# A change to a kernel

A Trainium2 kernel in Tile for eight cores. Each change is traced through the code before it is run; then its result is given, and at the end why.

## The reference

~~~python
import numpy as np
import jax
import jax.numpy as jnp
def _softmax(x, axis=-1):
    return jax.nn.softmax(x, axis=axis)
def _gelu(x):
    return jax.nn.gelu(x, approximate=True)
def _silu(x):
    return jax.nn.silu(x)
def _sigmoid(x):
    return jax.nn.sigmoid(x)
def _layernorm(x, axis=-1, eps=1e-5):
    m = jnp.mean(x, axis=axis, keepdims=True)
    v = jnp.var(x, axis=axis, keepdims=True)
    return (x - m) / jnp.sqrt(v + eps)
def _scatter_add(tgt, idx, src, axis=0):
    return tgt.at[idx].add(src)
def _segment_sum(src, seg, n):
    return jax.ops.segment_sum(src, seg, n)
kernel_name = 'mk_rec_standalone_d1_rec_9885f0'
def setup_float32(seed: int = 0):
    np.random.seed(seed)
    _w = jnp.asarray
    def _rec_inputs():
        import jax
        import jax.numpy as jnp
        _rk = jax.random.key(0)
        r_inputs = -8.4926e-05 + 0.999906 * jax.random.normal(jax.random.fold_in(_rk, 1), (4096, 201, 64), jnp.float32)
        return r_inputs
    r_inputs = _rec_inputs()
    def _L0_rec_setup():
        import jax, jax.numpy as jnp
        import numpy as np
        BN_EPS = 0.001
        NEG_SLOPE = 0.0003
        def _bn(x, gamma, beta, mean, var):
            return (x - mean) * jax.lax.rsqrt(var + BN_EPS) * gamma + beta
        key = jax.random.key(0)
        ks = jax.random.split(key, 24)
        B, T, D = (4096, 200, 64)
        s = lambda fan_in: 1.0 / np.sqrt(fan_in)
        return {'inputs': jax.random.normal(ks[0], (B, T + 1, D), dtype=jnp.float32), 'att_bn_gamma': jax.random.uniform(ks[1], (3 * D,), dtype=jnp.float32, minval=0.5, maxval=1.5), 'att_bn_beta': jax.random.normal(ks[2], (3 * D,), dtype=jnp.float32) * 0.1, 'att_bn_mean': jax.random.normal(ks[3], (3 * D,), dtype=jnp.float32) * 0.1, 'att_bn_var': jax.random.uniform(ks[4], (3 * D,), dtype=jnp.float32, minval=0.5, maxval=1.5), 'att_W1': jax.random.normal(ks[5], (3 * D, 128), dtype=jnp.float32) * s(3 * D), 'att_b1': jnp.zeros((128,), jnp.float32), 'att_W2': jax.random.normal(ks[6], (128, 64), dtype=jnp.float32) * s(128), 'att_b2': jnp.zeros((64,), jnp.float32), 'att_W3': jax.random.normal(ks[7], (64, 1), dtype=jnp.float32) * s(64), 'att_b3': jnp.zeros((1,), jnp.float32), 'din_bn_gamma': jax.random.uniform(ks[8], (2 * D,), dtype=jnp.float32, minval=0.5, maxval=1.5), 'din_bn_beta': jax.random.normal(ks[9], (2 * D,), dtype=jnp.float32) * 0.1, 'din_bn_mean': jax.random.normal(ks[10], (2 * D,), dtype=jnp.float32) * 0.1, 'din_bn_var': jax.random.uniform(ks[11], (2 * D,), dtype=jnp.float32, minval=0.5, maxval=1.5), 'din_W1': jax.random.normal(ks[12], (2 * D, 200), dtype=jnp.float32) * s(2 * D), 'din_b1': jnp.zeros((200,), jnp.float32), 'din_W2': jax.random.normal(ks[13], (200, 80), dtype=jnp.float32) * s(200), 'din_b2': jnp.zeros((80,), jnp.float32), 'f_W': jax.random.normal(ks[14], (80, 1), dtype=jnp.float32) * s(80), 'f_b': jnp.zeros((1,), jnp.float32)}
    _L0_rec_all = _L0_rec_setup()
    _L0_rec_in = {k: v for k, v in _L0_rec_all.items() if k in ('att_bn_gamma', 'att_bn_beta', 'att_bn_mean', 'att_bn_var', 'att_W1', 'att_b1', 'att_W2', 'att_b2', 'att_W3', 'att_b3', 'din_bn_gamma', 'din_bn_beta', 'din_bn_mean', 'din_bn_var', 'din_W1', 'din_b1', 'din_W2', 'din_b2', 'f_W', 'f_b', )}
    del _L0_rec_all
    return {
        "r_inputs": r_inputs,
        "L0_rec_att_bn_gamma": _L0_rec_in["att_bn_gamma"],
        "L0_rec_att_bn_beta": _L0_rec_in["att_bn_beta"],
        "L0_rec_att_bn_mean": _L0_rec_in["att_bn_mean"],
        "L0_rec_att_bn_var": _L0_rec_in["att_bn_var"],
        "L0_rec_att_W1": _L0_rec_in["att_W1"],
        "L0_rec_att_b1": _L0_rec_in["att_b1"],
        "L0_rec_att_W2": _L0_rec_in["att_W2"],
        "L0_rec_att_b2": _L0_rec_in["att_b2"],
        "L0_rec_att_W3": _L0_rec_in["att_W3"],
        "L0_rec_att_b3": _L0_rec_in["att_b3"],
        "L0_rec_din_bn_gamma": _L0_rec_in["din_bn_gamma"],
        "L0_rec_din_bn_beta": _L0_rec_in["din_bn_beta"],
        "L0_rec_din_bn_mean": _L0_rec_in["din_bn_mean"],
        "L0_rec_din_bn_var": _L0_rec_in["din_bn_var"],
        "L0_rec_din_W1": _L0_rec_in["din_W1"],
        "L0_rec_din_b1": _L0_rec_in["din_b1"],
        "L0_rec_din_W2": _L0_rec_in["din_W2"],
        "L0_rec_din_b2": _L0_rec_in["din_b2"],
        "L0_rec_f_W": _L0_rec_in["f_W"],
        "L0_rec_f_b": _L0_rec_in["f_b"],
    }
def reference_float32(r_inputs, L0_rec_att_bn_gamma, L0_rec_att_bn_beta, L0_rec_att_bn_mean, L0_rec_att_bn_var, L0_rec_att_W1, L0_rec_att_b1, L0_rec_att_W2, L0_rec_att_b2, L0_rec_att_W3, L0_rec_att_b3, L0_rec_din_bn_gamma, L0_rec_din_bn_beta, L0_rec_din_bn_mean, L0_rec_din_bn_var, L0_rec_din_W1, L0_rec_din_b1, L0_rec_din_W2, L0_rec_din_b2, L0_rec_f_W, L0_rec_f_b):
    import jax
    import jax.numpy as jnp
    def _L0_rec_ref(inputs, att_bn_gamma, att_bn_beta, att_bn_mean, att_bn_var, att_W1, att_b1, att_W2, att_b2, att_W3, att_b3, din_bn_gamma, din_bn_beta, din_bn_mean, din_bn_var, din_W1, din_b1, din_W2, din_b2, f_W, f_b):
        import jax, jax.numpy as jnp
        import numpy as np
        BN_EPS = 0.001
        NEG_SLOPE = 0.0003
        def _bn(x, gamma, beta, mean, var):
            return (x - mean) * jax.lax.rsqrt(var + BN_EPS) * gamma + beta
        user_click = inputs[:, :-1, :]
        news = inputs[:, -1, :]
        sub = news[:, None, :] - user_click
        news_b = jnp.broadcast_to(news[:, None, :], user_click.shape)
        emb = jnp.concatenate([user_click, sub, news_b], axis=-1)
        h = _bn(emb, att_bn_gamma, att_bn_beta, att_bn_mean, att_bn_var)
        h = jax.nn.relu(jnp.einsum('btf,fh->bth', h, att_W1) + att_b1)
        h = jax.nn.relu(jnp.einsum('bth,hk->btk', h, att_W2) + att_b2)
        ai = jax.nn.sigmoid(jnp.einsum('btk,ko->bto', h, att_W3) + att_b3)
        user = jnp.sum(ai * user_click, axis=1)
        x = jnp.concatenate([user, news], axis=-1)
        x = _bn(x, din_bn_gamma, din_bn_beta, din_bn_mean, din_bn_var)
        x = x @ din_W1 + din_b1
        x = jnp.where(x > 0, x, NEG_SLOPE * x)
        x = x @ din_W2 + din_b2
        x = jnp.where(x > 0, x, NEG_SLOPE * x)
        y = jax.nn.sigmoid(x @ f_W + f_b)
        return y
    y = _L0_rec_ref(r_inputs, L0_rec_att_bn_gamma, L0_rec_att_bn_beta, L0_rec_att_bn_mean, L0_rec_att_bn_var, L0_rec_att_W1, L0_rec_att_b1, L0_rec_att_W2, L0_rec_att_b2, L0_rec_att_W3, L0_rec_att_b3, L0_rec_din_bn_gamma, L0_rec_din_bn_beta, L0_rec_din_bn_mean, L0_rec_din_bn_var, L0_rec_din_W1, L0_rec_din_b1, L0_rec_din_W2, L0_rec_din_b2, L0_rec_f_W, L0_rec_f_b)
    return y
_drawn_inputs = setup_float32
def setup_float32(seed=0):
    import zlib
    import numpy as np
    out = dict(_drawn_inputs(seed))
    spreads = {'L0_rec_att_b1': (0.0, 0.582),
     'L0_rec_att_b2': (0.0, 0.524),
     'L0_rec_din_b1': (0.0, 0.505),
     'L0_rec_din_b2': (0.0, 0.576)}
    factors = {'L0_rec_att_bn_beta': 3.948,
     'L0_rec_att_bn_mean': 2.919,
     'L0_rec_din_bn_beta': 4.758,
     'L0_rec_din_bn_mean': 3.979}
    for name, (base, spread) in spreads.items():
        noise = np.random.default_rng([zlib.crc32(name.encode()), seed]).standard_normal(out[name].shape)
        drawn = base * np.exp(spread * noise) if base else spread * noise
        out[name] = jnp.asarray(drawn.astype(out[name].dtype))
    for name, factor in factors.items():
        out[name] = (out[name] * factor).astype(out[name].dtype)
    return out
def setup_inputs():
    return {k: jnp.asarray(v).astype(jnp.bfloat16) for k, v in setup_float32(0).items()}
def reference(**inputs):
    out = reference_float32(**{k: v.astype(jnp.float32) for k, v in inputs.items()})
    return jax.tree.map(lambda v: v.astype(jnp.bfloat16), out)
~~~

## The kernel

This version passes the check below.

~~~python
from contextlib import ExitStack
import concourse.tile as tile
from concourse import bass, mybir
from concourse import dve_ops
BF = mybir.dt.bfloat16
F32 = mybir.dt.float32
ALU = mybir.AluOpType
ACTF = mybir.ActivationFunctionType
ENG = mybir.EngineType
NB = 512
BLK = 32
NBLK = NB // BLK
SL = 50
IB = 25
NI = NBLK * IB
CH = 4
NCH = NI // CH
G = 2
EPS = 0.001
SLOPE = 0.0003
XTB = 7
BIG = 3.4028234663852886e38
def input_shard_spec():
    return {"r_inputs": (("core_a", "core_b", "hbm"), None, None)}
def col(v):
    return v.rearrange("(p o) -> p o", o=1)
def kernel(tc, ins, outs):
    nc = tc.nc
    x = ins["r_inputs"]
    P = {k[len("L0_rec_"):]: v for k, v in ins.items() if k != "r_inputs"}
    out = outs[0]
    with ExitStack() as es:
        es.enter_context(nc.allow_non_contiguous_dma(reason="small parameter vectors"))
        es.enter_context(nc.allow_low_precision(reason="bf16 activations"))
        cst = es.enter_context(tc.sbuf_pool(name="cst", bufs=1))
        xnp = es.enter_context(tc.sbuf_pool(name="xn", bufs=10))
        xtp = es.enter_context(tc.sbuf_pool(name="xt", bufs=XTB))
        h1p = es.enter_context(tc.sbuf_pool(name="h1", bufs=3))
        h2p = es.enter_context(tc.sbuf_pool(name="h2", bufs=9))
        aip = es.enter_context(tc.sbuf_pool(name="ai", bufs=2))
        map_ = es.enter_context(tc.sbuf_pool(name="ma", bufs=3))
        psp = es.enter_context(tc.psum_pool(name="psp", bufs=1))
        pa = [psp.tile([128, 512], F32, name=f"pa{r}") for r in range(2)]
        pb = psp.tile([128, 2, 512], F32, name="pb")
        p2 = [psp.tile([128, 512], F32, name=f"p2{q}") for q in range(2)]
        zw = psp.tile([128, 512], F32, name="zw")
        px = psp.tile([128, 512], F32, name="px")
        es.enter_context(tc.manual_schedule(engines={ENG.PE, ENG.Activation, ENG.DVE, ENG.Pool}))
        xn, xt = [None] * NBLK, [None] * NBLK
        def xsrc(k):
            return x[k * BLK:(k + 1) * BLK, 0:200, :].rearrange("b (j s) d -> b j (s d)", j=4)
        def load(k):
            xn[k] = xnp.tile([128, SL * 64], BF, name="xn")
            nc.sync.dma_start(out=xn[k][:], in_=xsrc(k))
        def flip(k):
            xt[k] = xtp.tile([128, IB, 128], BF, name="xt")
            nc.sync.dma_start_transpose(out=xt[k][:], in_=xn[k][:])
        def row(v):
            return v.rearrange("(o p) -> o p", o=1)
        def twice(v):
            return v.unsqueeze(0).to_broadcast([2] + list(v.shape))
        cuts = [0, 8, 16, IB]
        pieces = list(zip(cuts, cuts[1:]))
        xn0 = [cst.tile([128, b - a, 128], BF, name=f"xn0{a}") for a, b in pieces]
        xt0 = [cst.tile([128, b - a, 128], BF, name=f"xt0{a}") for a, b in pieces]
        def load0(q):
            a, b = pieces[q]
            nc.sync.dma_start(out=xn0[q][:].rearrange("p i q -> p (i q)"), in_=xsrc(0)[:, :, a * 128:b * 128])
        vgv = cst.tile([2, 192], BF, name="vgv")
        vbm = cst.tile([2, 192], BF, name="vbm")
        w1 = cst.tile([128, 3, 128], BF, name="w1")
        news = cst.tile([128, 4, 64], BF, name="news")
        b1 = cst.tile([65, 128], BF, name="b1")
        nc.scalar.dma_start(out=vgv[1:2, :], in_=row(P["att_bn_var"]))
        nc.gpsimd.dma_start(out=vgv[0:1, :], in_=row(P["att_bn_gamma"]))
        load0(0)
        for r in range(2):
            (nc.scalar if r else nc.sync).dma_start(out=w1[r * 64:(r + 1) * 64],
                                                    in_=P["att_W1"].rearrange("(c p) h -> p c h", p=64))
        nc.gpsimd.dma_start(out=vbm[0:1, :], in_=row(P["att_bn_beta"]))
        nc.gpsimd.dma_start(out=vbm[1:2, :], in_=row(P["att_bn_mean"]))
        load0(1)
        nc.sync.dma_start(out=news[:], in_=x[:, 200, :].rearrange("(n p) d -> p n d", p=128))
        load0(2)
        nc.scalar.preload_act_table_set("sigmoid_and_others")
        for k in range(1, XTB):
            load(k)
            if k > 1:
                flip(k - 1)
        ident = cst.tile([128, 128], BF, name="ident")
        nc.vector.memset(ident[:], 1.0)
        nc.gpsimd.affine_select(out=ident[:], in_=ident[:], compare_op=ALU.is_equal, fill=0.0, base=0,
                                pattern=[[-1, 128]], channel_multiplier=1)
        nc.gpsimd.dma_start(out=b1[64:65, :], in_=row(P["att_b1"]))
        half = cst.tile([128, 3], F32, name="half")
        nc.vector.memset(half[:], -0.5)
        mask = cst.tile([128, BLK], BF, name="mask")
        nc.vector.memset(mask[:], 1.0)
        newst = cst.tile([65, NB + BLK], BF, name="newst")
        nc.vector.memset(newst[0:64, NB:NB + BLK], 0.0)
        nc.vector.memset(newst[64:65, :], 1.0)
        def flip0(q, parts):
            o = 0
            for bank, n, copy in parts:
                pt = bank[:].bitcast(BF).rearrange("p (i q) -> p i q", q=128)
                for i in range(n):
                    nc.tensor.transpose(pt[:, i, :], xn0[q][:, o + i, :], ident[:])
                copy(out=xt0[q][:, o:o + n, :], in_=pt[:, 0:n, :])
                o += n
        pv = zw[:, 0:64].bitcast(BF)
        av = [cst.tile([128, 3, 2], F32, name=f"av{q}") for q in range(2)]
        def columns(v, q):
            for c in range(3):
                for r in range(2):
                    nc.tensor.transpose(pv[r * 64:(r + 1) * 64, 6 * q + 2 * c:6 * q + 2 * c + 2],
                                        v[:, c * 64:(c + 1) * 64], ident[0:2, 0:2])
            nc.vector.tensor_copy(out=av[q][:], in_=pv[:, 6 * q:6 * q + 6].rearrange("p (c q) -> p c q", q=2))
        columns(vgv, 0)
        ve = cst.tile([128, 3], F32, name="ve")
        nc.vector.tensor_scalar(out=ve[:], in0=av[0][:, :, 1], scalar1=EPS, scalar2=None, op0=ALU.add)
        rs_ = [cst.tile([128, 2], F32, name="rs0"), cst.tile([128, 1], F32, name="rs1")]
        nc.gpsimd.tensor_tensor(out=rs_[0][:], in0=ve[:, 0:2], in1=half[:, 0:2], op=ALU.pow)
        nc.gpsimd.tensor_tensor(out=rs_[1][:], in0=ve[:, 2:3], in1=half[:, 2:3], op=ALU.pow)
        flip0(0, [(px, 8, nc.scalar.copy)])
        wg = cst.tile([128, 2, 128], F32, name="wg")
        for c in (1, 0):
            nc.vector.tensor_scalar(out=wg[:, c, :], in0=w1[:, c, :], scalar1=av[0][:, c, 0:1], scalar2=None,
                                    op0=ALU.mult)
        columns(vbm, 1)
        tb = cst.tile([128, 128], F32, name="tb")
        nc.vector.tensor_scalar(out=tb[:], in0=wg[:, 1, :], scalar1=rs_[0][:, 1:2], scalar2=None, op0=ALU.mult)
        aw = cst.tile([128, 128], BF, name="aw")
        nc.vector.scalar_tensor_tensor(out=aw[:], in0=wg[:, 0, :], scalar=rs_[0][:, 0:1], in1=tb[:],
                                       op0=ALU.mult, op1=ALU.subtract)
        sc = cst.tile([64, 3], F32, name="sc")
        nc.vector.tensor_mul(out=sc[:, 0:2], in0=rs_[0][0:64, :], in1=av[0][0:64, 0:2, 0])
        nc.vector.tensor_mul(out=sc[:, 2:3], in0=rs_[1][0:64, :], in1=av[0][0:64, 2:3, 0])
        bw = cst.tile([65, 128], BF, name="bw")
        sh = cst.tile([64, 3], F32, name="sh")
        shb = cst.tile([64, 3], BF, name="shb")
        nc.vector.tensor_mul(out=sh[:], in0=sc[:], in1=av[1][0:64, :, 1])
        nc.vector.tensor_sub(out=shb[:], in0=av[1][0:64, :, 0], in1=sh[:])
        nc.vector.scalar_tensor_tensor(out=bw[0:64, :], in0=w1[0:64, 2, :], scalar=sc[:, 2:3], in1=tb[0:64, :],
                                       op0=ALU.mult, op1=ALU.add)
        i32 = cst.tile([128, 32], BF, name="i32")
        nc.gpsimd.tensor_add(out=i32[:], in0=ident[:, 0:32], in1=ident[:, 64:96])
        ind = cst.tile([128, CH, 32, 4], BF, name="ind")
        for i in range(CH):
            nc.gpsimd.tensor_copy(out=ind[:, i, :, :], in_=i32[:].unsqueeze(2).to_broadcast([128, 32, 4]))
        flip0(1, [(p2[1], 8, nc.vector.tensor_copy)])
        pn = p2[0][0:64, 0:256].bitcast(BF)
        for n in range(4):
            nc.tensor.transpose(pn[:, n * 128:(n + 1) * 128], news[:, n, :], ident[:])
        nc.scalar.copy(out=newst[0:64, 0:NB], in_=pn)
        w2 = cst.tile([128, 64], BF, name="w2")
        b2 = cst.tile([128, 1], BF, name="b2")
        w3 = cst.tile([128, 2], BF, name="w3")
        b3 = cst.tile([128, 1], BF, name="b3")
        nc.gpsimd.dma_start(out=w2[:], in_=P["att_W2"][:, :])
        for r in range(2):
            nc.gpsimd.dma_start(out=b2[r * 64:(r + 1) * 64, :], in_=col(P["att_b2"]))
        nc.gpsimd.memset(w3[:], 0.0)
        for r in range(2):
            nc.gpsimd.dma_start(out=w3[r * 64:(r + 1) * 64, r:r + 1], in_=P["att_W3"][:, :])
        nc.gpsimd.dma_start(out=b3[:], in_=P["att_b3"].rearrange("(o q) -> o q", o=1).to_broadcast([128, 1]))
        nc.gpsimd.affine_select(out=mask[:], in_=mask[:], compare_op=ALU.is_ge, fill=0.0, base=0,
                                pattern=[[-4, BLK]], channel_multiplier=1)
        nc.gpsimd.affine_select(out=mask[:], in_=mask[:], compare_op=ALU.is_ge, fill=0.0, base=3,
                                pattern=[[4, BLK]], channel_multiplier=-1)
        b2f = cst.tile([128, 1], F32, name="b2f")
        nc.gpsimd.tensor_copy(out=b2f[:], in_=b2[:])
        b3f = cst.tile([128, 1], F32, name="b3f")
        nc.gpsimd.tensor_copy(out=b3f[:], in_=b3[:])
        CCG = ((0, 1), (1, 4), (4, 10), (10, 16))
        ccx = [cst.tile([128, b - a, BLK * 4], F32, name=f"ccx{a}") for a, b in CCG]
        ce = [cst.tile([128, 4, 128], BF, name=f"ce{q}") for q in range(4)]
        pc = zw
        def cc_of(k):
            q = [q for q, (a, b) in enumerate(CCG) if a <= k < b][0]
            return ccx[q][:, k - CCG[q][0], :]
        def batch_part():
            for c in range(3):
                nc.tensor.matmul(p2[0][64:65, 256:384], shb[:, c:c + 1], w1[0:64, c, :], start=c == 0, stop=c == 2)
            nc.vector.tensor_add(out=bw[64:65, :], in0=p2[0][64:65, 256:384], in1=b1[64:65, :])
            nc.tensor.matmul(pc[:], bw[:], newst[:, 0:NB], start=True, stop=True)
            spread(0, nc.vector.tensor_copy)
        def spread(q, copy):
            a, b = CCG[q]
            copy(out=ccx[q][:].rearrange("h k (b j) -> h (k b) j", j=4),
                 in_=pc[:, a * BLK:b * BLK].unsqueeze(2).to_broadcast([128, (b - a) * BLK, 4]))
        def by_rows(q, copy):
            for k in range(4 * q, 4 * q + 4):
                for r in range(2):
                    nc.tensor.matmul(px[r * 64:(r + 1) * 64, (k - 4 * q) * 128:(k - 4 * q + 1) * 128],
                                     newst[:, k * BLK:k * BLK + 64], bw[:], start=True, stop=True)
            copy(out=ce[q][:].rearrange("p k h -> p (k h)"), in_=px[:])
        dv = cst.tile([64, 4, 2], BF, name="dv")
        d1 = cst.tile([64, 2, 200], BF, name="d1")
        db1 = cst.tile([65, 200], BF, name="db1")
        d2 = [cst.tile([101, 2, 80], BF, name=f"d2{q}") for q in range(2)]
        fw = [cst.tile([80, 1], BF, name=f"fw{q}") for q in range(2)]
        fb = cst.tile([1, 1], BF, name="fb")
        dvv = cst.tile([64, 2], F32, name="dvv")
        dsc = cst.tile([64, 2], F32, name="dsc")
        dsh = cst.tile([64, 2], F32, name="dsh")
        dshb = cst.tile([64, 2], BF, name="dshb")
        du = cst.tile([128, 200], BF, name="du")
        dn = cst.tile([65, 200], BF, name="dn")
        fbf = cst.tile([1, 1], F32, name="fbf")
        a1 = [cst.tile([101, 2, NB], BF, name=f"a1{q}") for q in range(2)]
        a2 = [cst.tile([80, NB], BF, name=f"a2{q}") for q in range(2)]
        y = cst.tile([1, NB], BF, name="y")
        def head_load():
            for q, n in enumerate(("gamma", "beta", "mean", "var")):
                nc.gpsimd.dma_start(out=dv[:, q, :], in_=P["din_bn_" + n].rearrange("(c p) -> p c", p=64))
            nc.gpsimd.dma_start(out=d1[:], in_=P["din_W1"].rearrange("(c p) h -> p c h", p=64))
            nc.gpsimd.dma_start(out=db1[64:65, :], in_=row(P["din_b1"]))
            nc.gpsimd.dma_start(out=d2[0][0:100], in_=P["din_W2"].rearrange("(c p) h -> p c h", p=100))
            nc.gpsimd.dma_start(out=d2[0][100:101, 0, :], in_=row(P["din_b2"]))
            nc.gpsimd.dma_start(out=fw[0][:], in_=P["f_W"][:, :])
            nc.gpsimd.dma_start(out=fb[:], in_=col(P["f_b"]))
        def head_fold():
            g = nc.gpsimd
            g.tensor_scalar(out=dvv[:], in0=dv[:, 3, :], scalar1=EPS, scalar2=1.0, op0=ALU.add, op1=ALU.mult)
            g.tensor_tensor(out=dsc[:], in0=dvv[:], in1=half[0:64, 0:2], op=ALU.pow)
            g.tensor_mul(out=dsc[:], in0=dsc[:], in1=dv[:, 0, :])
            g.tensor_mul(out=dsh[:], in0=dsc[:], in1=dv[:, 2, :])
            g.tensor_sub(out=dshb[:], in0=dv[:, 1, :], in1=dsh[:])
            g.tensor_scalar(out=du[0:64, :], in0=d1[:, 0, :], scalar1=dsc[:, 0:1], scalar2=1.0,
                            op0=ALU.mult, op1=ALU.mult)
            g.tensor_scalar(out=dn[0:64, :], in0=d1[:, 1, :], scalar1=dsc[:, 1:2], scalar2=1.0,
                            op0=ALU.mult, op1=ALU.mult)
            g.dma_start(out=du[64:128, :], in_=du[0:64, :])
            g.tensor_scalar(out=d2[1][0:100], in0=d2[0][0:100], scalar1=-1.0, scalar2=1.0, op0=ALU.mult, op1=ALU.mult)
            g.tensor_scalar(out=fw[1][:], in0=fw[0][:], scalar1=-1.0, scalar2=1.0, op0=ALU.mult, op1=ALU.mult)
            g.memset(a1[0][:, 0, :], 1.0)
            g.tensor_copy(out=fbf[:], in_=fb[:])
        def head_bias():
            for c in range(2):
                nc.tensor.matmul(px[64:65, 0:200], dshb[:, c:c + 1], d1[:, c, :], start=c == 0, stop=c == 1)
            nc.vector.tensor_add(out=dn[64:65, :], in0=px[64:65, 0:200], in1=db1[64:65, :])
        def leaky(o0, o1, z, dve):
            if dve:
                nc.vector.tensor_scalar(out=o0, in0=z, scalar1=0.0, scalar2=None, op0=ALU.max)
                nc.vector.tensor_scalar(out=o1, in0=z, scalar1=-SLOPE, scalar2=0.0, op0=ALU.mult, op1=ALU.max)
            else:
                nc.scalar.activation(out=o0, in_=z, func=ACTF.Relu)
                nc.scalar.activation(out=o1, in_=z, func=ACTF.Relu, scale=-SLOPE)
        def head(lo, hi, banks, dve=(False, False, False)):
            s, n = slice(lo, hi), hi - lo
            for m in range(2):
                ms = slice(m * 100, (m + 1) * 100)
                pd = banks[m][0:100, 0:n]
                nc.tensor.matmul(pd, dn[:, ms], newst[:, s], start=True, stop=False)
                nc.tensor.matmul(pd, du[:, ms], ust[:, s], start=False, stop=True)
                leaky(a1[0][0:100, m, s], a1[1][0:100, m, s], pd, dve[m])
                yield
            pd = banks[2][0:80, 0:n]
            nc.tensor.matmul(pd, d2[0][0:101, 0, :], a1[0][0:101, 0, s], start=True, stop=False)
            nc.tensor.matmul(pd, d2[1][0:100, 0, :], a1[1][0:100, 0, s], start=False, stop=False)
            nc.tensor.matmul(pd, d2[0][0:100, 1, :], a1[0][0:100, 1, s], start=False, stop=False)
            nc.tensor.matmul(pd, d2[1][0:100, 1, :], a1[1][0:100, 1, s], start=False, stop=True)
            leaky(a2[0][:, s], a2[1][:, s], pd, dve[2])
            yield
            pd = banks[3][0:1, 0:n]
            for q in range(2):
                nc.tensor.matmul(pd, fw[q][:], a2[q][:, s], start=q == 0, stop=q == 1)
            nc.scalar.activation(out=y[:, s], in_=pd, func=ACTF.Sigmoid, bias=fbf[:, 0:1])
        ust = cst.tile([128, NB], BF, name="ust")
        h1s, h2s, mas, ais = {}, {}, {}, {}
        def xt_ap(k, rs, i, n):
            if k:
                return xt[k][rs, i:i + n, :]
            q = [q for q, (a, b) in enumerate(pieces) if a <= i < b][0]
            return xt0[q][rs, i - cuts[q]:i - cuts[q] + n, :]
        def xn_ap(k, i, r):
            o = i * 128 + r * 64
            if k:
                return xn[k][:, o:o + 64]
            q = [q for q, (a, b) in enumerate(pieces) if a <= i < b][0]
            return xn0[q][:, i - cuts[q], r * 64:(r + 1) * 64]
        def segs(c):
            i = c * CH
            while i < (c + 1) * CH:
                k = i // IB
                e = min((c + 1) * CH, (k + 1) * IB)
                yield k, i - k * IB, e - i, i - c * CH
                i = e
        def row_tile(bank, c, r, open_=False):
            rs = slice(r * 64, (r + 1) * 64)
            for k, i0, n, o in segs(c):
                nc.tensor.matmul(bank[:, o * 128:(o + n) * 128], aw[rs, :], xt_ap(k, rs, i0, n),
                                 start=o == 0, stop=not open_, skip_group_check=True)
        def batch_tile(c):
            for k, i0, n, o in segs(c):
                nc.tensor.matmul(pa[1][:, o * 128:(o + n) * 128], ce[k // 4][64:128, k % 4, :], ind[64:128, 0:n, :, :],
                                 start=False, stop=True, skip_group_check=True)
        def addrelu(o_ap, i_ap, c):
            for k, i0, n, o in segs(c):
                sl = slice(o * 128, (o + n) * 128)
                nc.vector.custom_op(
                    dve_ops.TENSOR_ADD_SAT,
                    out=o_ap[:, sl].rearrange("p (i q) -> p i q", q=128),
                    in0=i_ap[:, sl].rearrange("p (i q) -> p i q", q=128),
                    in1=cc_of(k).unsqueeze(1).to_broadcast([128, n, 128]), s0=BIG, s1=0.0)
        def l1(n, between=None):
            a, b = n * G, n * G + 1
            row_tile(pa[1], a, 1, True)
            row_tile(pa[0], a, 0)
            if between is None:
                batch_tile(a)
            row_tile(pb[:, 0, :], b, 0)
            row_tile(pb[:, 1, :], b, 1)
            if between is not None:
                between()
                batch_tile(a)
            ha = [h1p.tile([128, 512], BF, name=f"ha{r}") for r in range(2)]
            hb = h1p.tile([128, 2, 512], BF, name="hb")
            h1s[a] = [h[:] for h in ha]
            h1s[b] = [hb[:, r, :] for r in range(2)]
            nc.scalar.activation(out=ha[1][:], in_=pa[1][:], func=ACTF.Relu)
            addrelu(ha[0][:], pa[0][:], a)
            ss = list(segs(b))
            if len(ss) == 1:
                nc.vector.custom_op(
                    dve_ops.TENSOR_ADD_SAT,
                    out=hb[:].rearrange("p r (i q) -> p (r i) q", q=128),
                    in0=pb[:].rearrange("p r (i q) -> p (r i) q", q=128),
                    in1=cc_of(ss[0][0]).unsqueeze(1).to_broadcast([128, 2 * CH, 128]), s0=BIG, s1=0.0)
            else:
                for r in range(2):
                    addrelu(hb[:, r, :], pb[:, r, :], b)
        def l2(c):
            for r in range(2):
                nc.tensor.matmul(p2[c % 2][r * 64:(r + 1) * 64, :], w2[:], h1s[c][r], start=True, stop=True)
            h2s[c] = h2p.tile([128, CH * 128], BF, name="h2")
            nc.scalar.activation(out=h2s[c][:], in_=p2[c % 2][:], func=ACTF.Relu, bias=b2f[:, 0:1])
        def gate(k, lo, hi, v):
            if lo == 0:
                ais[k] = aip.tile([128, SL], F32, name="ai")
                mas[k] = {}
            m = map_.tile([128, 2 * (hi - lo), BLK], BF, name="ma" if hi - lo == IB else f"ma{lo}")
            a = ais[k][:, 2 * lo:2 * hi]
            nc.scalar.activation(out=a, in_=zw[:, k % 2 * 64 + 2 * lo:k % 2 * 64 + 2 * hi], func=ACTF.Sigmoid, bias=b3f[:, 0:1])
            v.tensor_tensor(out=m[:], in0=mask[:].unsqueeze(1).to_broadcast([128, 2 * (hi - lo), BLK]),
                            in1=a.unsqueeze(2).to_broadcast([128, 2 * (hi - lo), BLK]), op=ALU.mult)
            for i in range(lo, hi):
                mas[k][i] = m[:, 2 * (i - lo):2 * (i - lo) + 2, :]
        def l3(gi):
            k, i = divmod(gi, IB)
            c, o = divmod(gi, CH)
            for r in range(2):
                zo = k % 2 * 64 + 2 * i
                nc.tensor.matmul(zw[r * 64:(r + 1) * 64, zo:zo + 2],
                                 h2s[c][:, o * 128 + r * 64:o * 128 + (r + 1) * 64], w3[:],
                                 start=gi == 0, stop=True, skip_group_check=True)
        def wsum(k, i):
            for r in range(2):
                nc.tensor.matmul(zw[r * 64:(r + 1) * 64, 128:128 + BLK], xn_ap(k, i, r), mas[k][i][:, r, :],
                                 start=i == 0, stop=i == IB - 1, skip_group_check=True)
            if i == IB - 1:
                nc.vector.tensor_copy(out=ust[:, k * BLK:(k + 1) * BLK], in_=zw[:, 128:128 + BLK])
        zp = wp = 0
        ready = {}
        flipped = XTB - 1
        last = (NBLK - 1) * IB
        def gates(lim, most=10):
            nonlocal zp
            for _ in range(most):
                if zp >= min(lim * CH, NI) or (zp % IB == 0 and zp >= 2 * IB and wp <= (zp // IB - 2) * IB):
                    return
                l3(zp)
                zp += 1
                if zp % IB == 0 and zp < NI:
                    gate(zp // IB - 1, 0, IB, nc.gpsimd)
                    ready[zp // IB - 1] = rnd
                    return
        def sums(most):
            nonlocal wp
            for _ in range(most):
                if wp >= last or ready.get(wp // IB, rnd) + 1 >= rnd:
                    return
                wsum(*divmod(wp, IB))
                wp += 1
                if wp % IB == 0:
                    return
        NR = NCH // G
        heads = []
        for rnd in range(NR):
            g = rnd * G
            while flipped < min(NBLK, (g * CH) // IB + XTB):
                if flipped + 1 < NBLK:
                    load(flipped + 1)
                flip(flipped)
                flipped += 1
            if rnd == 0:
                def between():
                    batch_part()
                    by_rows(0, nc.scalar.copy)
                    flip0(2, [(p2[1], 8, nc.scalar.copy), (p2[0], 1, nc.scalar.copy)])
                l1(0, between)
                spread(1, nc.scalar.copy)
                continue
            l1(rnd)
            if rnd in (1, 2):
                spread(rnd + 1, nc.scalar.copy)
            if rnd in (3, 4, 5):
                by_rows(rnd - 2, nc.scalar.copy)
            if rnd == 6:
                head_load()
            if rnd == 12:
                head_fold()
            if rnd == 16:
                head_bias()
            if wp >= 8 * IB and not heads:
                heads.append(head(0, 8 * BLK, [px] * 4))
            if wp >= 13 * IB and len(heads) == 1:
                heads.append(head(8 * BLK, 13 * BLK, [px] * 4))
            if heads and rnd % 2 == 0:
                next(heads[-1], None)
            lim = g - 2 * G
            if zp < NI and zp // IB < min(zp + 10, lim * CH) // IB:
                sums(min(13, IB - 1 - wp % IB))
                gates(lim)
            else:
                gates(lim)
                sums(13)
            for c in range(g - G, g):
                l2(c)
        rnd = NR
        for h in heads:
            for _ in h:
                pass
        gates(NCH - 2 * G, 25)
        for c in range(NCH - G, NCH):
            l2(c)
        gates(NCH - G, 25)
        assert last < zp < NI
        cut = zp - last
        gate(NBLK - 1, 0, cut, nc.vector)
        rnd += 3
        while wp < last:
            sums(25)
        gates(NCH, 25)
        assert zp == NI
        gate(NBLK - 1, cut, IB, nc.vector)
        for i in range(IB):
            wsum(NBLK - 1, i)
        done = 13 * BLK
        for _ in head(done, NB, [pa[0], pa[1], pb[:, 0, :], pb[:, 1, :]], (True, False, True)):
            pass
        every = cst.tile([1, 8, NB], BF, name="every")
        with tc.collective(replica_groups=[list(range(8))], shared_outs=[every[:]], sems=1) as co:
            (recv,) = co.sems
            inc = co.remote_dma_broadcast_einops(every[:], y[:], remote_sem=recv, repeat="R p f -> S p R f")
            co.wait_inc(recv, inc, acquire=[every[:]])
        nc.sync.dma_start(out=out[:, :].rearrange("(p f) o -> p (f o)", p=1), in_=every[:].rearrange("p r f -> p (r f)"))
~~~

## The check

Each version is built for the chip and then run in the instruction-level simulator with its race detector on. The run must end, and the outputs must be finite and agree with the reference within bounds. A version can fail by a data race, a semaphore race, a deadlock, NaN or inf, wrong values, a read of memory that it has not written, or a refusal by the build. The simulator fills memory that was never written with NaN and refuses most reads of bytes that still belong to an earlier tile. Tile gives a tile its slot at its first write; tiles of one tag take their slots in the order in which the code first writes them, while other ready work may be reordered; a deadlock over slots is found when the kernel is built.

## Change 1, to the kernel above

~~~diff
--- before.py
+++ after.py
@@ -36,7 +36,7 @@
         xnp = es.enter_context(tc.sbuf_pool(name="xn", bufs=10))
         xtp = es.enter_context(tc.sbuf_pool(name="xt", bufs=XTB))
         h1p = es.enter_context(tc.sbuf_pool(name="h1", bufs=3))
-        h2p = es.enter_context(tc.sbuf_pool(name="h2", bufs=9))
+        h2p = es.enter_context(tc.sbuf_pool(name="h2", bufs=11))
         aip = es.enter_context(tc.sbuf_pool(name="ai", bufs=2))
         map_ = es.enter_context(tc.sbuf_pool(name="ma", bufs=3))
         psp = es.enter_context(tc.psum_pool(name="psp", bufs=1))
@@ -79,8 +79,8 @@
                                                     in_=P["att_W1"].rearrange("(c p) h -> p c h", p=64))
         nc.gpsimd.dma_start(out=vbm[0:1, :], in_=row(P["att_bn_beta"]))
         nc.gpsimd.dma_start(out=vbm[1:2, :], in_=row(P["att_bn_mean"]))
+        nc.sync.dma_start(out=news[:], in_=x[:, 200, :].rearrange("(n p) d -> p n d", p=128))
         load0(1)
-        nc.sync.dma_start(out=news[:], in_=x[:, 200, :].rearrange("(n p) d -> p n d", p=128))
         load0(2)
         nc.scalar.preload_act_table_set("sigmoid_and_others")
         for k in range(1, XTB):
@@ -127,6 +127,10 @@
             nc.vector.tensor_scalar(out=wg[:, c, :], in0=w1[:, c, :], scalar1=av[0][:, c, 0:1], scalar2=None,
                                     op0=ALU.mult)
         columns(vbm, 1)
+        pn = p2[0][0:64, 0:256].bitcast(BF)
+        for n in range(4):
+            nc.tensor.transpose(pn[:, n * 128:(n + 1) * 128], news[:, n, :], ident[:])
+        nc.scalar.copy(out=newst[0:64, 0:NB], in_=pn)
         tb = cst.tile([128, 128], F32, name="tb")
         nc.vector.tensor_scalar(out=tb[:], in0=wg[:, 1, :], scalar1=rs_[0][:, 1:2], scalar2=None, op0=ALU.mult)
         aw = cst.tile([128, 128], BF, name="aw")
@@ -147,21 +151,15 @@
         ind = cst.tile([128, CH, 32, 4], BF, name="ind")
         for i in range(CH):
             nc.gpsimd.tensor_copy(out=ind[:, i, :, :], in_=i32[:].unsqueeze(2).to_broadcast([128, 32, 4]))
-        flip0(1, [(p2[1], 8, nc.vector.tensor_copy)])
-        pn = p2[0][0:64, 0:256].bitcast(BF)
-        for n in range(4):
-            nc.tensor.transpose(pn[:, n * 128:(n + 1) * 128], news[:, n, :], ident[:])
-        nc.scalar.copy(out=newst[0:64, 0:NB], in_=pn)
         w2 = cst.tile([128, 64], BF, name="w2")
         b2 = cst.tile([128, 1], BF, name="b2")
-        w3 = cst.tile([128, 2], BF, name="w3")
+        w3 = cst.tile([128, 1], BF, name="w3")
         b3 = cst.tile([128, 1], BF, name="b3")
         nc.gpsimd.dma_start(out=w2[:], in_=P["att_W2"][:, :])
         for r in range(2):
             nc.gpsimd.dma_start(out=b2[r * 64:(r + 1) * 64, :], in_=col(P["att_b2"]))
-        nc.gpsimd.memset(w3[:], 0.0)
         for r in range(2):
-            nc.gpsimd.dma_start(out=w3[r * 64:(r + 1) * 64, r:r + 1], in_=P["att_W3"][:, :])
+            nc.gpsimd.dma_start(out=w3[r * 64:(r + 1) * 64, :], in_=P["att_W3"][:, :])
         nc.gpsimd.dma_start(out=b3[:], in_=P["att_b3"].rearrange("(o q) -> o q", o=1).to_broadcast([128, 1]))
         nc.gpsimd.affine_select(out=mask[:], in_=mask[:], compare_op=ALU.is_ge, fill=0.0, base=0,
                                 pattern=[[-4, BLK]], channel_multiplier=1)
@@ -178,10 +176,11 @@
         def cc_of(k):
             q = [q for q, (a, b) in enumerate(CCG) if a <= k < b][0]
             return ccx[q][:, k - CCG[q][0], :]
-        def batch_part():
+        def batch_part(second):
             for c in range(3):
                 nc.tensor.matmul(p2[0][64:65, 256:384], shb[:, c:c + 1], w1[0:64, c, :], start=c == 0, stop=c == 2)
             nc.vector.tensor_add(out=bw[64:65, :], in0=p2[0][64:65, 256:384], in1=b1[64:65, :])
+            second()
             nc.tensor.matmul(pc[:], bw[:], newst[:, 0:NB], start=True, stop=True)
             spread(0, nc.vector.tensor_copy)
         def spread(q, copy):
@@ -291,9 +290,10 @@
             for k, i0, n, o in segs(c):
                 nc.tensor.matmul(bank[:, o * 128:(o + n) * 128], aw[rs, :], xt_ap(k, rs, i0, n),
                                  start=o == 0, stop=not open_, skip_group_check=True)
-        def batch_tile(c):
+        def batch_tile(c, r):
+            rs = slice(r * 64, (r + 1) * 64)
             for k, i0, n, o in segs(c):
-                nc.tensor.matmul(pa[1][:, o * 128:(o + n) * 128], ce[k // 4][64:128, k % 4, :], ind[64:128, 0:n, :, :],
+                nc.tensor.matmul(pa[r][:, o * 128:(o + n) * 128], ce[k // 4][rs, k % 4, :], ind[rs, 0:n, :, :],
                                  start=False, stop=True, skip_group_check=True)
         def addrelu(o_ap, i_ap, c):
             for k, i0, n, o in segs(c):
@@ -303,23 +303,26 @@
                     out=o_ap[:, sl].rearrange("p (i q) -> p i q", q=128),
                     in0=i_ap[:, sl].rearrange("p (i q) -> p i q", q=128),
                     in1=cc_of(k).unsqueeze(1).to_broadcast([128, n, 128]), s0=BIG, s1=0.0)
-        def l1(n, between=None):
+        def l1(n, lim, between=None):
             a, b = n * G, n * G + 1
-            row_tile(pa[1], a, 1, True)
-            row_tile(pa[0], a, 0)
-            if between is None:
-                batch_tile(a)
-            row_tile(pb[:, 0, :], b, 0)
-            row_tile(pb[:, 1, :], b, 1)
-            if between is not None:
-                between()
-                batch_tile(a)
+            e = 1 - n % 2
+            row_tile(pa[e], a, e, True)
+            row_tile(pa[1 - e], a, 1 - e)
             ha = [h1p.tile([128, 512], BF, name=f"ha{r}") for r in range(2)]
             hb = h1p.tile([128, 2, 512], BF, name="hb")
             h1s[a] = [h[:] for h in ha]
             h1s[b] = [hb[:, r, :] for r in range(2)]
-            nc.scalar.activation(out=ha[1][:], in_=pa[1][:], func=ACTF.Relu)
-            addrelu(ha[0][:], pa[0][:], a)
+            if between is None:
+                batch_tile(a, e)
+                gates(1 - e, lim, 16)
+                row_tile(pb[:, 1 - e, :], b, 1 - e)
+                row_tile(pb[:, e, :], b, e)
+            else:
+                between(lambda: [row_tile(pb[:, r, :], b, r) for r in range(2)])
+                batch_tile(a, e)
+            gates(e, lim, 4 if lim * CH - zp[e] < 14 else 10)
+            nc.scalar.activation(out=ha[e][:], in_=pa[e][:], func=ACTF.Relu)
+            addrelu(ha[1 - e][:], pa[1 - e][:], a)
             ss = list(segs(b))
             if len(ss) == 1:
                 nc.vector.custom_op(
@@ -337,44 +340,54 @@
             nc.scalar.activation(out=h2s[c][:], in_=p2[c % 2][:], func=ACTF.Relu, bias=b2f[:, 0:1])
         def gate(k, lo, hi, v):
             if lo == 0:
-                ais[k] = aip.tile([128, SL], F32, name="ai")
+                ais[k] = aip.tile([128, IB, 2], F32, name="ai")
                 mas[k] = {}
-            m = map_.tile([128, 2 * (hi - lo), BLK], BF, name="ma" if hi - lo == IB else f"ma{lo}")
-            a = ais[k][:, 2 * lo:2 * hi]
-            nc.scalar.activation(out=a, in_=zw[:, k % 2 * 64 + 2 * lo:k % 2 * 64 + 2 * hi], func=ACTF.Sigmoid, bias=b3f[:, 0:1])
-            v.tensor_tensor(out=m[:], in0=mask[:].unsqueeze(1).to_broadcast([128, 2 * (hi - lo), BLK]),
-                            in1=a.unsqueeze(2).to_broadcast([128, 2 * (hi - lo), BLK]), op=ALU.mult)
+            n = hi - lo
+            m = map_.tile([128, n, 2, BLK], BF, name="ma" if n == IB else f"ma{lo}")
+            for r in range(2):
+                o = k % 2 * 32
+                nc.scalar.activation(out=ais[k][:, lo:hi, r], in_=(zw, px)[r][:, o + lo:o + hi], func=ACTF.Sigmoid,
+                                     bias=b3f[:, 0:1])
+            v.tensor_tensor(out=m[:].rearrange("p i r b -> p (i r) b"),
+                            in0=mask[:].unsqueeze(1).to_broadcast([128, 2 * n, BLK]),
+                            in1=ais[k][:, lo:hi, :].rearrange("p i r -> p (i r)").unsqueeze(2)
+                            .to_broadcast([128, 2 * n, BLK]), op=ALU.mult)
             for i in range(lo, hi):
-                mas[k][i] = m[:, 2 * (i - lo):2 * (i - lo) + 2, :]
-        def l3(gi):
+                mas[k][i] = m[:, i - lo, :, :]
+        def l3(gi, r):
             k, i = divmod(gi, IB)
             c, o = divmod(gi, CH)
-            for r in range(2):
-                zo = k % 2 * 64 + 2 * i
-                nc.tensor.matmul(zw[r * 64:(r + 1) * 64, zo:zo + 2],
-                                 h2s[c][:, o * 128 + r * 64:o * 128 + (r + 1) * 64], w3[:],
-                                 start=gi == 0, stop=True, skip_group_check=True)
+            rs = slice(r * 64, (r + 1) * 64)
+            zo = k % 2 * 32 + i
+            nc.tensor.matmul((zw, px)[r][:, zo:zo + 1], h2s[c][rs, o * 128:(o + 1) * 128], w3[rs, :],
+                             start=gi == 0 or r == 1, stop=True, skip_group_check=True)
         def wsum(k, i):
             for r in range(2):
-                nc.tensor.matmul(zw[r * 64:(r + 1) * 64, 128:128 + BLK], xn_ap(k, i, r), mas[k][i][:, r, :],
+                nc.tensor.matmul(zw[r * 64:(r + 1) * 64, 64:64 + BLK], xn_ap(k, i, r), mas[k][i][:, r, :],
                                  start=i == 0, stop=i == IB - 1, skip_group_check=True)
             if i == IB - 1:
-                nc.vector.tensor_copy(out=ust[:, k * BLK:(k + 1) * BLK], in_=zw[:, 128:128 + BLK])
-        zp = wp = 0
+                nc.vector.tensor_copy(out=ust[:, k * BLK:(k + 1) * BLK], in_=zw[:, 64:64 + BLK])
+        zp = [0, 0]
+        wp = 0
         ready = {}
         flipped = XTB - 1
         last = (NBLK - 1) * IB
-        def gates(lim, most=10):
-            nonlocal zp
+        NR = NCH // G
+        def gates(r, lim, most):
             for _ in range(most):
-                if zp >= min(lim * CH, NI) or (zp % IB == 0 and zp >= 2 * IB and wp <= (zp // IB - 2) * IB):
+                z = zp[r]
+                if rnd in ready.values() and rnd < NR:
                     return
-                l3(zp)
-                zp += 1
-                if zp % IB == 0 and zp < NI:
-                    gate(zp // IB - 1, 0, IB, nc.gpsimd)
-                    ready[zp // IB - 1] = rnd
+                if z >= min(lim * CH, NI) or (z % IB == 0 and z >= 2 * IB and wp <= (z // IB - 2) * IB):
                     return
+                l3(z, r)
+                zp[r] += 1
+                if zp[r] % IB == 0 and zp[r] < NI:
+                    if zp[1 - r] >= zp[r]:
+                        k = zp[r] // IB - 1
+                        gate(k, 0, IB, nc.gpsimd)
+                        ready[k] = rnd
+                        return
         def sums(most):
             nonlocal wp
             for _ in range(most):
@@ -384,7 +397,7 @@
                 wp += 1
                 if wp % IB == 0:
                     return
-        NR = NCH // G
+        HEADS = (0, 7 * BLK, 12 * BLK)
         heads = []
         for rnd in range(NR):
             g = rnd * G
@@ -394,14 +407,15 @@
                 flip(flipped)
                 flipped += 1
             if rnd == 0:
-                def between():
-                    batch_part()
+                def between(second):
+                    batch_part(second)
                     by_rows(0, nc.scalar.copy)
-                    flip0(2, [(p2[1], 8, nc.scalar.copy), (p2[0], 1, nc.scalar.copy)])
-                l1(0, between)
+                    flip0(1, [(p2[1], 8, nc.scalar.copy)])
+                l1(0, 0, between)
+                flip0(2, [(p2[1], 8, nc.scalar.copy), (p2[0], 1, nc.scalar.copy)])
                 spread(1, nc.scalar.copy)
                 continue
-            l1(rnd)
+            l1(rnd, g - 2 * G)
             if rnd in (1, 2):
                 spread(rnd + 1, nc.scalar.copy)
             if rnd in (3, 4, 5):
@@ -412,42 +426,42 @@
                 head_fold()
             if rnd == 16:
                 head_bias()
-            if wp >= 8 * IB and not heads:
-                heads.append(head(0, 8 * BLK, [px] * 4))
-            if wp >= 13 * IB and len(heads) == 1:
-                heads.append(head(8 * BLK, 13 * BLK, [px] * 4))
-            if heads and rnd % 2 == 0:
+            if len(heads) < 2 and wp * BLK >= HEADS[len(heads) + 1] * IB:
+                heads.append(head(HEADS[len(heads)], HEADS[len(heads) + 1], [px] * 4))
+            elif heads:
                 next(heads[-1], None)
-            lim = g - 2 * G
-            if zp < NI and zp // IB < min(zp + 10, lim * CH) // IB:
-                sums(min(13, IB - 1 - wp % IB))
-                gates(lim)
-            else:
-                gates(lim)
-                sums(13)
             for c in range(g - G, g):
                 l2(c)
+            print('DBG', rnd, zp, wp)
+            sums(10)
+        for h in heads:
+            assert next(h, None) is None
         rnd = NR
-        for h in heads:
-            for _ in h:
-                pass
-        gates(NCH - 2 * G, 25)
+        for r in range(2):
+            gates(r, NCH - 2 * G, 25)
+        for _ in range(4):
+            if min(zp) < (NCH - 2 * G) * CH:
+                rnd += 1
+                sums(25)
+                for r in range(2):
+                    gates(r, NCH - 2 * G, 25)
+        assert min(zp) == (NCH - 2 * G) * CH
+        cut = (NCH - 2 * G) * CH - last
+        gate(NBLK - 1, 0, cut, nc.vector)
         for c in range(NCH - G, NCH):
             l2(c)
-        gates(NCH - G, 25)
-        assert last < zp < NI
-        cut = zp - last
-        gate(NBLK - 1, 0, cut, nc.vector)
         rnd += 3
-        while wp < last:
-            sums(25)
-        gates(NCH, 25)
-        assert zp == NI
-        gate(NBLK - 1, cut, IB, nc.vector)
+        for c in range(NCH - 2 * G, NCH, G):
+            for r in range(2):
+                gates(r, c + G, 25)
+            gate(NBLK - 1, cut, cut + G * CH, nc.vector)
+            for _ in range(2):
+                sums(25)
+            assert wp == last
+            cut += G * CH
         for i in range(IB):
             wsum(NBLK - 1, i)
-        done = 13 * BLK
-        for _ in head(done, NB, [pa[0], pa[1], pb[:, 0, :], pb[:, 1, :]], (True, False, True)):
+        for _ in head(HEADS[-1], NB, [pa[0], pa[1], pb[:, 0, :], pb[:, 1, :]], (True, False, True)):
             pass
         every = cst.tile([1, 8, NB], BF, name="every")
         with tc.collective(replica_groups=[list(range(8))], shared_outs=[every[:]], sems=1) as co:
~~~

### Trace

1. Hunks in order.
   - `h2p` goes from 9 to 11 buffers.
   - The `news` load moves before `load0(1)`, and the `pn` transposes into `p2[0]` move earlier. `flip0(1,...)` moves into `between`.
   - `w3` becomes [128,1] and loses its memset.
   - `batch_part` takes `second`. `batch_tile` takes `r` and writes `pa[r]`.
   - `l1` alternates `e` and calls `gates`.
   - `gate` reads `(zw, px)[r]`. `l3` writes one column of `zw` or `px` from a 64-row operand. `wsum` moves to `zw[:, 64:96]`.
   - `zp` becomes a pair, `HEADS` changes the head splits, and the tail loops and asserts are rewritten.

2. Early moves. `newst[0:64, 0:NB]` is written by `nc.scalar.copy(... in_=pn)` before `batch_part` and `by_rows` read it. `xt0[1]` covers i from 8 to 15. Round 0 reads chunks 0 to 7 from `xt0[0]`, and round 1 reads 8 to 15 after `flip0(1)`. Round 2 reads 16 to 23 after `flip0(2)`. `w3` is filled on both halves by the two DMAs, so the missing memset leaves no unwritten byte.

3. `batch_tile(a, e)` with e = 0 reads `ce[...][0:64]` and `ind[0:64]`. `by_rows` writes `px` for both r and copies all 128 rows. `i32` is `ident[:, 0:32]` plus `ident[:, 64:96]`, so rows 0 to 31 select as rows 64 to 95 do. In `l1`, `pa[r]` is always fed from row half r, so no bank there mixes row tiles. This holds.

4. Meaning of `l3`. `h2` has r and k on its partitions and (o, bj) on its columns. `h2s[c][rs, o*128:(o+1)*128]` against `w3[rs, :]` gives z for all 128 bj at (i, r). `gate` writes `ais[k][:, lo:hi, r]`, and the mask product flattens (i, r) in the same order. The arithmetic is right if the columns survive.

5. Do the accumulate bits spoil `zw`? `l3(0,0)` starts and clears the bank, and later r = 0 writes do not start. Columns of parity k are reused two blocks later; `wp <= (z // IB - 2) * IB` requires `wsum(k-2, 0)`, whose start clears both 64-partition halves, to be issued first. The running sum at 64:96 is disjoint from columns 0 to 56. The `zw` half is sound. In `px` every `l3` has start set, so it overwrites.

6. Do the build asserts hold? Running the counters (L = 8·rnd − 16):
   - Round 3 ends at `zp` = [4, 8], round 4 at [16, 12], round 5 at [20, 24].
   - Round 6: r = 0 goes to 32, r = 1 reaches 25 and fires `gate(0)`, and `ready[0]` = 6.
   - Round 8: [48, 44], `wp` = 10. Round 9 fires `gate(1)`. Round 16: [112, 108], `wp` = 75.
   - Round 49: r = 1 stops at 375 because `wp` is 325 at that call, r = 0 is at 372, then `wp` becomes 335.

7. Tail: `gates(0, 96, 25)` reaches 375 and fires `gate(14)`, and r = 1 goes to 384. The repair loop sets `rnd` to 51, `sums` brings `wp` to 350, and r = 0 reaches 384. `cut` is 9. With `rnd` 54, `sums` brings `wp` to 375, and the gates cover 9:17 and 17:25. All the asserts hold. The head generators yield None, so `next(h, None) is None` holds in any case; the second head starts near round 45 and gets its four calls in rounds 46 to 49.

8. Slots. Trailing `l3` is about five chunks behind `l2`, against 11 `h2` buffers. `ma` blocks are consumed by `wsum` before the third following gate. The growth is 2 KiB of `h2` and a few KiB of small `ma` tags. Summing the large tiles (xn 64000, xt 44800, h1 12288, h2 11264, ma 9600, about 10 KB of tail masks, and roughly 52 KB of constants) gives near 204000 bytes, about 9 KiB under the usable 208 KiB. No cycle or overflow appears.

9. Who else writes `px` while z waits there? In round 3, `l1(3, 2)` runs `gates(1, 2, 16)`, which puts z for gi 0 to 7 in `px[:, 0:8]`. Chunks 0 and 1 of `h2s` came from round 1. After that call, `if rnd in (3, 4, 5): by_rows(rnd - 2, nc.scalar.copy)` executes. `by_rows` writes `px[r * 64:(r + 1) * 64, (k - 4 * q) * 128:...]` with start, for four k and both r, which is all 512 columns of all 128 partitions. Columns 0 to 7 are replaced by the batch term.

10. Does anything rewrite them? `zp[1]` has advanced, so no. Rounds 4 and 5 repeat the loss: before `by_rows(3)` in round 5, `zp[1]` is 24, so columns 0 to 23 all go. `gate(0, ...)` in round 6 then reads `px[:, 0:25]`, of which only column 24 is a logit. In block 0, 24 of 25 odd-step logits on every partition are batch terms. They are finite and already written, and tracked dependences order the accesses in code order. No read check fires.

11. The loss recurs. `head_bias` in round 16 writes `px[64:65, 0:200]` while z columns 0 to 24 for block 4 are pending. Each `next(heads[-1], None)` writes `px[0:100, 0:224]` or smaller in rounds 31 to 34 and 46 to 49, over both parity ranges, so logits pending then are lost too. The old code kept both halves in `zw`, so `px` was free for these uses.

12. Could a bank conflict come first? In round 16, `gates(1, ...)` issues `l3(107, 1)` on rows 64 to 127 into `px`. The next PE instruction is the `head_bias` matmul on rows 0 to 63 into the same bank. The Trainium skill's PSUM page says different row tiles may not write one bank at the same time and that software must separate them. Whether that rule bears on this pair is left open here.

13. Weighing: the loss of r = 1 logits in rounds 3 to 5 is certain on every schedule and makes half the attention weights of a 32-row block wrong on every core, with further losses at the heads. Whether the `px` row-tile pair in round 16 conflicts is left open and ranks second. The forecast is a run that ends with finite but wrong values.

Verdict before the run: it gives wrong values (chance of passing: 3 in 100).

### Result

The version gave wrong values.

~~~text
AssertionError: relative error 1.416374e-01 > 2e-2
assert 0.1416374465237364 < 0.02
~~~

## Trying a fix

Steps 9 to 11 found it: the relative error 1.416374e-01 against 2e-2 comes from `px` logits overwritten by `by_rows`, `head_bias` and `head`. The repair fills `ce` before round 3, moves head columns past 56, and puts `head_bias` in round 17.

~~~diff
--- before.py
+++ after.py
@@ -237,6 +237,6 @@
         def head_bias():
             for c in range(2):
-                nc.tensor.matmul(px[64:65, 0:200], dshb[:, c:c + 1], d1[:, c, :], start=c == 0, stop=c == 1)
-            nc.vector.tensor_add(out=dn[64:65, :], in0=px[64:65, 0:200], in1=db1[64:65, :])
+                nc.tensor.matmul(px[64:65, 256:456], dshb[:, c:c + 1], d1[:, c, :], start=c == 0, stop=c == 1)
+            nc.vector.tensor_add(out=dn[64:65, :], in0=px[64:65, 256:456], in1=db1[64:65, :])
         def leaky(o0, o1, z, dve):
             if dve:
@@ -415,18 +415,18 @@
                 flip0(2, [(p2[1], 8, nc.scalar.copy), (p2[0], 1, nc.scalar.copy)])
                 spread(1, nc.scalar.copy)
+                by_rows(1, nc.scalar.copy)
                 continue
             l1(rnd, g - 2 * G)
             if rnd in (1, 2):
                 spread(rnd + 1, nc.scalar.copy)
-            if rnd in (3, 4, 5):
-                by_rows(rnd - 2, nc.scalar.copy)
+                by_rows(rnd + 1, nc.scalar.copy)
             if rnd == 6:
                 head_load()
             if rnd == 12:
                 head_fold()
-            if rnd == 16:
+            if rnd == 17:
                 head_bias()
             if len(heads) < 2 and wp * BLK >= HEADS[len(heads) + 1] * IB:
-                heads.append(head(HEADS[len(heads)], HEADS[len(heads) + 1], [px] * 4))
+                heads.append(head(HEADS[len(heads)], HEADS[len(heads) + 1], [px[:, 256:512]] * 4))
             elif heads:
                 next(heads[-1], None)
~~~

All `by_rows` calls now precede the first `l3`, and the head writes only columns 256 and up, while logits end at column 56. Its groups stay unbroken in PE order, so their starts cost nothing: each r = 1 `l3` starts itself. The widest head needs 224 of 256 columns. In round 17 `pb` and `zw` matmuls precede `head_bias`. No tile grows; an unseen second fault is the remaining risk. Chance of passing: 88 in 100.

The patched version passed the check.

The run confirms that nothing overwrites pending logits enough to breach the bound; the patched version was not run on a chip. The patch cures the fault and adds no wait of its own. It gives up spreading `by_rows` over rounds 3 to 5. The leftover `print('DBG', ...)` could go.

## Why change 1 failed

The deciding rule is in the code: a column of `px` that holds a logit must not be rewritten before `gate` reads it. The earlier kernel kept every logit in `zw`, which left `px` free as scratch. The share of each overwrite was not run. A chip would overwrite the same logits and go wrong too (not run).

The trace in hindsight. The forecast was right; steps 9 and 10 decided it, and their counts recompute. Step 6 is false at "r = 0 is at 372": it ends round 49 at 370, going from 366 by four. The tail counts still hold. Step 11 is false at "z columns 0 to 24 for block 4 are pending": in round 16 `zp[1]` is 108, so only gi 100 to 107, columns 0 to 7, are pending. Step 2's "chunks 0 to 7" are the steps i 0 to 7, that is chunks 0 and 1. Step 8 is false at "a few KiB of small `ma` tags": the tail masks cover 25 steps in both versions, 9600 bytes over three buffers either way, so of the two only `h2` grows. Its constants sum is an estimate. Step 12's row-tile pair, `l3(107, 1)` then `head_bias` in one bank, stood in the failing version, whose run did not report it. In the patched version `head_bias` follows the `pb` row tiles and the r = 0 `l3` calls of round 17, which use its own rows 0 to 63 last. The asserts and slots raised no error.

To carry over. When a change parks values in a PSUM tile that served as scratch, list every other writer of that tile and compare its columns and round with the interval from the first parked write to the read.
